# A change to a kernel

A Trainium2 kernel in raw Bass. Each change is traced through the code before it is run; then its result is given, and at the end why.

## The inputs

From the reference program:

~~~python
kernel_name = 'mk_gnn_preln_d2_gnn_r32_7ff68d'
~~~

The reference program's inputs, by name, type and shape:

~~~text
x: float32 [256, 512]
src: int32 [4352]
dst: int32 [4352]
L0_gnn_W: float32 [512, 512]
L0_gnn_b: float32 [512]
L0_gnn_diffusion_weights: float32 [4]
L1_gnn_W1: float32 [512, 2048]
L1_gnn_b1: float32 [2048]
L1_gnn_W2: float32 [2048, 512]
L1_gnn_b2: float32 [512]
~~~

## The kernel

This version passes the check below. Parts that the changes do not touch are left out, as marked.

~~~python
from contextlib import ExitStack
import concourse.bass as bass
from concourse import mybir
F32 = mybir.dt.float32
F32R = mybir.dt.float32r
BF16 = mybir.dt.bfloat16
I32 = mybir.dt.int32
ALU = mybir.AluOpType
ACT = mybir.ActivationFunctionType
AX = mybir.AxisListType
P = 128
EPS = 1e-5
NORM_FLOOR = 1e-12
GROUP = 64
TINY = 1e-30
def gnn_block(nc, x, src, dst, w, b, dw, w1, b1, w2, b2, out):
    N, D = x.shape
    E = src.shape[0]
    H = w1.shape[1]
    NT = N // P
    DT = D // P
    HT = H // P
    ET = E // P
    NG = D // GROUP
    UNIT = DT * D
    UPM = H // D
    PER = D // P
    PAIRS = ET // 2
    assert ET % 2 == 0
    ONEHOTS = 4
    GROUPS = [2] * ((PAIRS - 3) // 2) + [1] * (PAIRS - (PAIRS - 3) // 2 * 2)
    HALF = D // 2
    ZR = 3
    UNITS = 1 + 2 * UPM
    RAW = 3
    SLOTS = UNITS - 2
    slot = [u if u < SLOTS else u - SLOTS for u in range(UNITS)]
    with ExitStack() as ctx:
        def sb(name, shape, dt=F32):
            return ctx.enter_context(nc.sbuf_tensor(name, shape, dt))
        def sem(name):
            return ctx.enter_context(nc.semaphore(name))
        raw = sb("raw", [P, RAW, DT, D])
        wt_hi = sb("wt_hi", [P, SLOTS, DT, D], F32R)
        wt_lo = sb("wt_lo", [P, SLOTS, DT, D], F32R)
        x_sb = sb("x_sb", [P, NT, D])
        work = sb("work", [P, NT, D])
        temp = sb("temp", [P, NT, D])
        feat_hi = sb("feat_hi", [P, DT, N], F32R)
        feat_lo = sb("feat_lo", [P, DT, N], F32R)
        node_hi = sb("node_hi", [P, NT, D], F32R)
        node_lo = sb("node_lo", [P, NT, D], F32R)
        z_sb = sb("z_sb", [P, ZR, N])
        z_hi = sb("z_hi", [P, ZR, N], F32R)
        z_lo = sb("z_lo", [P, ZR, N], F32R)
        onehots = sb("onehots", [P, ONEHOTS, 2, N, 2], BF16)
        count_t = sb("count_t", [P, NT, N])
        both = temp[:, 1, :].rearrange("p (t n) -> p t n", n=N)
        m_t = sb("m_t", [P, NT, N], F32R)
        s_adj = sb("s_adj", [P, NT, N], F32R)
        poly_hi = sb("poly_hi", [P, NT, N], F32R)
        poly_lo = sb("poly_lo", [P, NT, N], F32R)
        b_hi = sb("b_hi", [P, NT, N], F32R)
        b_lo = sb("b_lo", [P, NT, N], F32R)
        column = sb("column", [P, N, 2], BF16)
        row = sb("row", [P, NT])
        eye = sb("eye", [P, NT, N])
        ones_r = sb("ones_r", [P, P], F32R)
        wi_hi = sb("wi_hi", [P, 3, P], F32R)
        wi_lo = sb("wi_lo", [P, 3, P], F32R)
# ... lines 71 to 84 left out
        dw_sb = sb("dw_sb", [P, 4])
# ... lines 86 to 88 left out
        minus_half = sb("minus_half", [P, NT])
        rstd = sb("rstd", [P, NT])
        shift = sb("shift", [P, NT])
        stats2 = sb("stats2", [P, NT, 6])
        mean_var2 = sb("mean_var2", [P, NT, 2])
        root2, inv2, inv2_dinv, newton_a, newton_b, scale2, shift2 = (
            sb(n, [P, NT]) for n in ("root2", "inv2", "inv2_dinv", "newton_a", "newton_b", "scale2",
                                     "shift2"))
        row_sum = sb("row_sum", [P, NT])
        r_inv = sb("r_inv", [P, NT])
        r_w3 = sb("r_w3", [P, NT])
        deg = sb("deg", [P, NT])
        dinv = sb("dinv", [P, NT])
        dinv_eye = work[:, 1, 0:N].rearrange("p (t n) -> p t n", n=P)
        dinv_row = sb("dinv_row", [P, N])
        norm = sb("norm", [P, 6, NT, NG])
        tiny = sb("tiny", [P, 1])
        eps = sb("eps", [P, 1])
        floor_scale = sb("floor_scale", [P, NT])
        deg_root = sb("deg_root", [P, NT])
        ps = [ctx.enter_context(nc.psum_tensor(f"bank{i}", [P, 512], F32)) for i in range(8)]
        ps_count = [ps[0], ps[1]]
        ps_h0t = [ps[2], ps[3]]
        ps_bias1 = ps[6][:, 0:HT]
        ps_q = [ps[4], ps[5]]
        ps_tr = [ps[6], ps[7]]
        ps_kp = [ps[2], ps[3]]
        ps_b = [ps[0], ps[1]]
        ps_deg = [ps[2][:, 384:386], ps[3][:, 384:386]]
        ps_dinv = ps[2][:, 0:N]
        ps_bq = [ps[6], ps[7]]
        ps_agg = [ps[0], ps[1], ps[2], ps[3]]
        ps_z = [ps[6], ps[7], ps[0]]
        ps_v = [ps[2], ps[3]]
        ps_out = [ps[4], ps[5]]
        ps_deg_root = ps[5][0:1, 0:N]
        ident = eye[:, 0, 0:P]
        w_eye = temp[:, 1, 0:3 * P].rearrange("p (k n) -> p k n", n=P)
        edges_in, dw_in, bias0_in, bias1_in, bias2_in = (
            sem(n) for n in ("edges_in", "dw_in", "bias0_in", "bias1_in", "bias2_in"))
        x_in = [sem(f"x_in{t}") for t in range(NT)]
        unit_in = [sem(f"unit_in{u}") for u in range(UNITS)]
        stored = sem("stored")
        w_eye_done = sem("w_eye_done")
        iota_done, consts_done, rstd_done, dinv_done, m_t_done, bias0_lo_done, bias2_lo_done = (
            sem(n) for n in ("iota_done", "consts_done", "rstd_done", "dinv_done", "m_t_done", "bias0_lo_done",
                             "bias2_lo_done"))
        deg_root_done, floor_scale_done = (
            sem(n) for n in ("deg_root_done", "floor_scale_done"))
        hi_done = [sem(f"hi_done{u}") for u in range(UNITS)]
        lo_done = [sem(f"lo_done{u}") for u in range(UNITS)]
        table_ready = sem("table_ready")
        count_t_done = [sem(f"count_t_done{t}") for t in range(NT)]
        poly_hi_done = [sem(f"poly_hi_done{t}") for t in range(NT)]
        h0_done, bias0_hi_done, bias1_done, h0t_hi_done, wi_hi_done = (
            sem(n) for n in ("h0_done", "bias0_hi_done", "bias1_done", "h0t_hi_done", "wi_hi_done"))
        b_hi_done, q_hi_done, relu_done, dinv_row_done, deg_root_hi_done, bias2_hi_done = (
            sem(n) for n in ("b_hi_done", "q_hi_done", "relu_done", "dinv_row_done", "deg_root_hi_done",
                             "bias2_hi_done"))
        root2_done, h1_hi_done, agg_hi_done, z_done, v_hi_done, square_done, root3_done = (
            sem(n) for n in ("root2_done", "h1_hi_done", "agg_hi_done", "z_done", "v_hi_done", "square_done",
                             "root3_done"))
        eye_done, var_done, shift_done, onehot_done, h0t_lo_done, s_done, r_done = (
            sem(n) for n in ("eye_done", "var_done", "shift_done", "onehot_done", "h0t_lo_done", "s_done", "r_done"))
        wi_lo_done, poly_lo_done, b_lo_done, q_lo_done, deg_done, dinv_eye_done = (
            sem(n) for n in ("wi_lo_done", "poly_lo_done", "b_lo_done", "q_lo_done", "deg_done", "dinv_eye_done"))
        x1_done, var2_done, shift2_done, h1_lo_done, agg_done, diag_r_done = (
            sem(n) for n in ("x1_done", "var2_done", "shift2_done", "h1_lo_done", "agg_done", "diag_r_done"))
        z_hi_done, z_lo_done, v_lo_done, sum_done, scaled_done, deg_root_lo_done, dve_own = (
            sem(n) for n in ("z_hi_done", "z_lo_done", "v_lo_done", "sum_done", "scaled_done",
                             "deg_root_lo_done", "dve_own"))
        tile_done = [sem(f"tile_done{t}") for t in range(NT)]
        agg_lo_done = [sem(f"agg_lo_done{c}") for c in range(DT)]
        counted, h0t_ps_done, bias1_ps_done, tr_ps_done, kp_ps_done, b_ps_done, q_ps_done = (
            sem(n) for n in ("counted", "h0t_ps_done", "bias1_ps_done", "tr_ps_done", "kp_ps_done", "b_ps_done",
                             "q_ps_done"))
        deg_ps_done, dinv_ps_done, deg_root_ps_done, bq_ps_done, agg_ps_done, z_ps_done, z_used, v_ps_done, out_ps_done = (
            sem(n) for n in ("deg_ps_done", "dinv_ps_done", "deg_root_ps_done", "bq_ps_done", "agg_ps_done", "z_ps_done", "z_used",
                             "v_ps_done", "out_ps_done"))
# ... lines 168 to 172 left out
        def unit_dram(u):
            return w_rows if u == 0 else w1_rows[u - 1] if u <= UPM else w2_rows[u - 1 - UPM]
        def w_part(part, c):
            return part[:, slot[0], c, :]
        def w1_part(part, c, j):
            return part[:, slot[1 + j // PER], c, (j % PER) * P:(j % PER + 1) * P]
        def w2_part(part, j):
            return part[:, slot[1 + UPM + j // PER], j % PER, :]
        def work_feat(c):
            return work[:].rearrange("p t d -> p (t d)")[:, c * N:(c + 1) * N]
        def agg_lo(eng, unit, c):
            eng.wait_ge(agg_hi_done, c + 1)
            unit.tensor_tensor(feat_lo[:, c, :], work_feat(c), feat_hi[:, c, :].bitcast(F32),
                               ALU.subtract).then_inc(agg_lo_done[c], 1)
        def split_waits(eng, u, part_done):
            if u == UNITS - 2:
                eng.wait_ge(q_ps_done, NT)
            if u == UNITS - 1:
                eng.wait_ge(z_ps_done, PER)
# ... lines 192 to 207 left out
        def _(pool):
            nc.gpsimd.iota(column[:], [[1, N], [0, 2]], base=0, channel_multiplier=0,
                           allow_small_or_imprecise_dtypes=True).then_inc(iota_done, 1)
            nc.gpsimd.iota(row[:], [[P, NT]], base=0, channel_multiplier=1,
                           allow_small_or_imprecise_dtypes=True).then_inc(iota_done, 1)
            nc.gpsimd.memset(minus_half[:], -0.5).then_inc(consts_done, 1)
            nc.gpsimd.memset(ones_r[:].bitcast(F32), 1.0).then_inc(consts_done, 1)
            nc.gpsimd.memset(tiny[:], TINY).then_inc(consts_done, 1)
            nc.gpsimd.memset(eps[:], EPS).then_inc(consts_done, 1)
            pool.wait_ge(dw_in, 16)
            pool.wait_ge(eye_done, NT)
            for k in range(3):
                nc.gpsimd.tensor_scalar(w_eye[:, k, :], ident, dw_sb[:, k:k + 1], 0.0, ALU.mult,
# ... lines 221 to 224 left out
            def split_lo(u, c):
                pool.wait_ge(hi_done[u], c + 1)
                split_waits(pool, u, lo_done)
                nc.gpsimd.tensor_tensor(wt_lo[:, slot[u], c, :], raw[:, u % RAW, c, :],
                                        wt_hi[:, slot[u], c, :].bitcast(F32), ALU.subtract).then_inc(lo_done[u], 1)
# ... lines 230 to 235 left out
            nc.gpsimd.tensor_tensor(bias0_lo, bias0, bias0_hi.bitcast(F32),
                                    ALU.subtract).then_inc(bias0_lo_done, 1)
            for c in range(DT):
                split_lo(1, c)
            pool.wait_ge(eye_done, NT)
            for t in range(NT):
                pool.wait_ge(count_t_done[t], 1)
                nc.gpsimd.tensor_tensor(m_t[:, t, :], count_t[:, t, :], eye[:, t, :], ALU.add).then_inc(m_t_done, 1)
            pool.wait_ge(deg_done, NT)
            nc.gpsimd.tensor_tensor(dinv[:], deg[:], minus_half[:], ALU.pow).then_inc(dinv_done, 1)
            pool.wait_ge(dinv_done, 1)
            nc.gpsimd.tensor_tensor(deg_root[:], deg[:], dinv[:], ALU.mult).then_inc(deg_root_done, 1)
            nc.gpsimd.tensor_scalar(floor_scale[:], dinv[:], 1.0 / NORM_FLOOR, 0.0, ALU.mult,
                                    ALU.add).then_inc(floor_scale_done, 1)
            for c in range(2):
                split_lo(3, c)
            pool.wait_ge(bias2_hi_done, 1)
            nc.gpsimd.tensor_tensor(bias2_lo, bias2[:], bias2_hi.bitcast(F32), ALU.subtract).then_inc(bias2_lo_done, 1)
            for c in range(2, DT):
                split_lo(3, c)
            for c in range(2):
                split_lo(4, c)
# ... lines 258 to 269 left out
        def _(act):
# ... lines 271 to 275 left out
            def split_hi(u, c):
                if c == 0:
                    act.wait_ge(unit_in[u], 16)
                    split_waits(act, u, hi_done)
                nc.scalar.activation(wt_hi[:, slot[u], c, :], raw[:, u % RAW, c, :], ACT.Copy).then_inc(hi_done[u], 1)
            act.wait_ge(consts_done, 2)
            nc.scalar.activation(ready[:], ones_r[:, 0:1].bitcast(F32), ACT.Sqrt).then_inc(table_ready, 1)
            act.wait_ge(w_eye_done, 3)
            nc.scalar.activation(wi_hi[:], w_eye, ACT.Copy).then_inc(wi_hi_done, 1)
            for c in range(2):
                split_hi(0, c)
# ... lines 287 to 302 left out
            act.wait_ge(bias1_ps_done, 1)
            nc.scalar.activation(bias1[:], ps_bias1, ACT.Copy).then_inc(bias1_done, 1)
            act.wait_ge(counted, PAIRS)
            nc.scalar.activation(count_t[:, 0, :], ps_count[0][:, 0:N], ACT.Copy).then_inc(count_t_done[0], 1)
            def q_hi(t):
                act.wait_ge(q_ps_done, t + 1)
                nc.scalar.activation(node_hi[:, t, :], ps_q[t][:], ACT.Copy).then_inc(q_hi_done, 1)
            act.wait_ge(r_done, 1)
            nc.scalar.activation(poly_hi[:, 0, :], s_adj[:, 0, :].bitcast(F32), ACT.Copy,
                                 scale=r_w3[:, 0:1]).then_inc(poly_hi_done[0], 1)
            q_hi(0)
            split_hi(2, 2)
            for t in range(NT):
# ... lines 316 to 332 left out
            split_hi(3, 2)
            act.wait_ge(deg_root_ps_done, 1)
            nc.scalar.activation(deg_root_hi, ps_deg_root, ACT.Copy).then_inc(deg_root_hi_done, 1)
            act.wait_ge(consts_done, 4)
            act.wait_ge(var2_done, 1)
            nc.scalar.activation(root2[:], mean_var2[:, :, 1], ACT.Sqrt, bias=eps[:]).then_inc(root2_done, 1)
            split_hi(3, 3)
            for t in range(NT):
                act.wait_ge(shift2_done, 1)
                for k in range(2):
                    at = slice(k * HALF, (k + 1) * HALF)
# ... lines 344 to 379 left out
        def _(dve):
            own = [0]
            def mine(ins):
                own[0] += 1
                ins.then_inc(dve_own, 1)
                return own[0]
            def after(ins):
                dve.wait_ge(dve_own, mine(ins))
            def split_lo(u, c):
                dve.wait_ge(hi_done[u], c + 1)
                nc.vector.tensor_tensor(wt_lo[:, slot[u], c, :], raw[:, u % RAW, c, :],
                                        wt_hi[:, slot[u], c, :].bitcast(F32), ALU.subtract).then_inc(lo_done[u], 1)
            dve.wait_ge(iota_done, 2)
            for t in range(NT):
                nc.vector.tensor_scalar(eye[:, t, :], column[:, :, 0], row[:, t:t + 1], None, ALU.is_equal).then_inc(eye_done, 1)
            dve.wait_ge(edges_in, 32)
            after(nc.vector.tensor_copy(edge_b[:].rearrange("p q s e -> p s q e"),
                                        edge_i[:].rearrange("p s (q e) -> p s q e", e=2)))
            def onehot(g):
                q, n = sum(GROUPS[:g]), GROUPS[g]
                if q + n > ONEHOTS:
                    dve.wait_ge(counted, q + n - ONEHOTS)
                full = [P, 2 * n, N, 2]
                nc.vector.tensor_tensor(
                    onehots[:, q % ONEHOTS:q % ONEHOTS + n].rearrange("p q s v e -> p (q s) v e"),
                    edge_b[:, q:q + n].rearrange("p q s e -> p (q s) e").unsqueeze(2).broadcast_to(full),
                    column[:].unsqueeze(1).broadcast_to(full), ALU.is_equal).then_inc(onehot_done, n)
# ... lines 407 to 422 left out
            for k in range(2):
                dve.wait_ge(h0t_hi_done, k + 1)
                nc.vector.tensor_tensor(feat_lo[:, 2 * k:2 * k + 2, :], ps_h0t[k][:].rearrange("p (c n) -> p c n", n=N),
                                        feat_hi[:, 2 * k:2 * k + 2, :].bitcast(F32), ALU.subtract).then_inc(h0t_lo_done, 1)
            dve.wait_ge(counted, PAIRS)
            nc.vector.tensor_copy(count_t[:, 1, :], ps_count[1][:, 0:N]).then_inc(count_t_done[1], 1)
            for t in range(NT):
                dve.wait_ge(tr_ps_done, t + 1)
                dve.wait_ge(count_t_done[t], 1)
                n_both = mine(nc.vector.tensor_tensor(both[:, t, :], ps_tr[t][:, 0:N], count_t[:, t, :], ALU.add))
            for t in range(NT):
                dve.wait_ge(dve_own, n_both - NT + 1 + t)
                nc.vector.scalar_tensor_tensor(out=s_adj[:, t, :], in0=both[:, t, :], scalar=1.0,
                                               in1=eye[:, t, :], op0=ALU.min, op1=ALU.add,
                                               accum_out=row_sum[:, t:t + 1]).then_inc(s_done, 1)
            dve.wait_ge(s_done, NT)
            after(nc.vector.reciprocal(r_inv[:], row_sum[:]))
            nc.vector.tensor_scalar(r_w3[:], r_inv[:], dw_sb[:, 3:4], None, ALU.mult).then_inc(r_done, 1)
            dve.wait_ge(r_done, 1)
            nc.vector.tensor_scalar(poly_hi[:, 1, :], s_adj[:, 1, :].bitcast(F32), r_w3[:, 1:2], None,
                                    ALU.mult).then_inc(poly_hi_done[1], 1)
            for t in range(NT):
                dve.wait_ge(poly_hi_done[t], 1)
                nc.vector.scalar_tensor_tensor(out=poly_lo[:, t, :], in0=s_adj[:, t, :].bitcast(F32),
                                               scalar=r_w3[:, t:t + 1], in1=poly_hi[:, t, :].bitcast(F32),
                                               op0=ALU.mult, op1=ALU.subtract).then_inc(poly_lo_done, 1)
            for t in range(NT):
                nc.vector.tensor_scalar(diag_r[:, t, :], ident, row_sum[:, t:t + 1], None, ALU.mult).then_inc(diag_r_done, 1)
            def q_lo(t):
                dve.wait_ge(q_hi_done, t + 1)
                nc.vector.tensor_tensor(node_lo[:, t, :], ps_q[t][:], node_hi[:, t, :].bitcast(F32),
                                        ALU.subtract).then_inc(q_lo_done, 1)
            q_lo(0)
            for t in range(NT):
                dve.wait_ge(poly_hi_done[t], 2)
                nc.vector.scalar_tensor_tensor(out=poly_lo[:, t, :], in0=ps_kp[t][:, 0:N], scalar=r_inv[:, t:t + 1],
                                               in1=poly_hi[:, t, :].bitcast(F32), op0=ALU.mult,
# ... lines 460 to 474 left out
            def x1(t):
                dve.wait_ge(relu_done, t + 1)
                nc.vector.tensor_tensor(x_sb[:, t, :], temp[:, t, :], x_sb[:, t, :], ALU.add).then_inc(x1_done, 1)
            def x1_stats(t):
                dve.wait_ge(x1_done, t + 1)
                return mine(nc.vector.bn_stats(stats2[:, t, :], x_sb[:, t, :]))
            def x1_norm(t):
                dve.wait_ge(shift2_done, 1)
                return mine(nc.vector.tensor_scalar(temp[:, t, :], x_sb[:, t, :], scale2[:, t:t + 1],
                                                    shift2[:, t:t + 1], ALU.mult, ALU.add))
            def h1_lo(t, n_norm):
                dve.wait_ge(dve_own, n_norm)
                for k in range(2):
                    at = slice(k * HALF, (k + 1) * HALF)
                    dve.wait_ge(h1_hi_done, 2 * t + k + 1)
                    nc.vector.scalar_tensor_tensor(out=node_lo[:, t, at], in0=temp[:, t, at], scalar=0.0,
                                                   in1=node_hi[:, t, at].bitcast(F32), op0=ALU.max,
                                                   op1=ALU.subtract).then_inc(h1_lo_done, 1)
            for t in range(NT):
                x1(t)
                n_stats = x1_stats(t)
            for t in range(NT):
                dve.wait_ge(dve_own, n_stats - NT + 1 + t)
                last = nc.vector.bn_aggr(mean_var2[:, t, :], stats2[:, t, :])
                if t < NT - 1:
                    n_moments = mine(last)
            last.then_inc(var2_done, 1)
            dve.wait_ge(deg_root_hi_done, 1)
            nc.vector.tensor_tensor(deg_root_lo, ps_deg_root, deg_root_hi.bitcast(F32),
                                    ALU.subtract).then_inc(deg_root_lo_done, 1)
            mean2, var2 = mean_var2[:, :, 0], mean_var2[:, :, 1]
            dve.wait_ge(root2_done, 1)
            after(nc.vector.reciprocal(inv2[:], root2[:]))
            dve.wait_ge(dve_own, n_moments)
            dve.wait_ge(var2_done, 1)
            n_a = mine(nc.vector.scalar_tensor_tensor(out=newton_a[:], in0=var2, scalar=EPS, in1=inv2[:],
                                                      op0=ALU.add, op1=ALU.mult))
            n_d = mine(nc.vector.tensor_tensor(inv2_dinv[:], inv2[:], dinv[:], ALU.mult))
            dve.wait_ge(dve_own, n_a)
            n_b = mine(nc.vector.scalar_tensor_tensor(out=newton_b[:], in0=newton_a[:], scalar=-0.5, in1=inv2[:],
                                                      op0=ALU.mult, op1=ALU.mult))
            dve.wait_ge(dve_own, max(n_b, n_d))
            after(nc.vector.scalar_tensor_tensor(out=scale2[:], in0=newton_b[:], scalar=1.5, in1=inv2_dinv[:],
                                                 op0=ALU.add, op1=ALU.mult))
            nc.vector.scalar_tensor_tensor(out=shift2[:], in0=mean2, scalar=-1.0, in1=scale2[:],
                                           op0=ALU.mult, op1=ALU.mult).then_inc(shift2_done, 1)
            n_norm0 = x1_norm(0)
            n_norm1 = x1_norm(1)
# ... lines 523 to 565 left out
        def _(pe):
            def product(bank, terms, done=None, start=True, stop=True):
                for i, (stationary, moving) in enumerate(terms):
                    last = nc.tensor.matmul(bank, stationary, moving, start=start and i == 0,
                                            stop=stop and i == len(terms) - 1)
                if done is not None:
                    last.then_inc(done, 1)
            def q_terms(t):
                at = slice(t * P, (t + 1) * P)
                return ([(feat_hi[:, c, at], w_part(wt_hi, c)) for c in range(DT)]
                        + [(feat_hi[:, c, at], w_part(wt_lo, c)) for c in range(DT)]
                        + [(ones_r[0:1, :], bias0_hi), (ones_r[0:1, :], bias0_lo)]
                        + [(feat_lo[:, c, at], w_part(wt_hi, c)) for c in range(DT)])
            terms = [q_terms(t) for t in range(NT)]
            LAST = len(terms[0])
            def q_part(t, first, end):
                product(ps_q[t][:], terms[t][first:end], q_ps_done if end == LAST else None, start=first == 0,
                        stop=end == LAST)
            for q in range(PAIRS):
                pe.wait_ge(onehot_done, q + 1)
                for e in range(2):
                    for s in range(NT):
# ... lines 588 to 608 left out
            q_part(0, 4, 8)
            pe.wait_ge(bias1_done, 1)
            for t in range(NT):
                for s in range(NT):
                    pe.wait_ge(count_t_done[s], 1)
                    last = nc.tensor.transpose(ps_tr[t][:, s * P:(s + 1) * P], count_t[:, s, t * P:(t + 1) * P], ident)
                last.then_inc(tr_ps_done, 1)
            pe.wait_ge(consts_done, 2)
            pe.wait_ge(bias0_lo_done, 1)
            pe.wait_ge(h0t_lo_done, 2)
            q_part(0, 8, LAST)
            def times_wi(banks, k, start):
                for m in range(NT):
                    for part in (wi_hi, wi_lo):
                        nc.tensor.matmul(banks[m][:, 0:N], part[:, k, :], s_adj[:, m, :], start=start and part is wi_hi,
                                         stop=False, skip_group_check=True)
            def times_poly(banks, poly_count, done):
                for c in range(NT):
                    pe.wait_ge(poly_lo_done, poly_count + c + 1)
                    for m in range(NT):
                        at = slice(m * P, (m + 1) * P)
                        for part in (poly_hi, poly_lo):
                            last = nc.tensor.matmul(banks[m][:, 0:N], s_adj[:, c, at], part[:, c, :], start=False,
                                                    stop=c == NT - 1 and part is poly_lo, skip_group_check=True)
                        if c == NT - 1:
                            last.then_inc(done, 1)
# ... lines 635 to 644 left out
                    nc.tensor.matmul(ps_b[m][:, m * P:(m + 1) * P], part[:, 0, :], diag_r[:, m, :], start=False,
                                     stop=False, skip_group_check=True)
            q_part(1, 8, 10)
            times_poly(ps_b, NT, b_ps_done)
            q_part(1, 10, LAST)
            pe.wait_ge(m_t_done, NT)
            for t in range(NT):
                product(ps_deg[t], [(m_t[:, s, t * P:(t + 1) * P], ones_r[:, 0:2]) for s in range(NT)], deg_ps_done)
            pe.wait_ge(b_lo_done, NT)
            pe.wait_ge(q_lo_done, NT)
            for t in range(NT):
                at = slice(t * P, (t + 1) * P)
                product(ps_bq[t][:], [(l[:, s, at], r[:, s, :]) for s in range(NT)
                                      for l, r in ((b_hi, node_hi), (b_lo, node_hi), (b_hi, node_lo))], bq_ps_done)
            pe.wait_ge(dinv_eye_done, NT)
            for t in range(NT):
                last = nc.tensor.matmul(ps_dinv[:, t * P:(t + 1) * P], ones_r[:].bitcast(F32), dinv_eye[:, t, :],
# ... lines 662 to 664 left out
            for t in range(NT):
                last = nc.tensor.matmul(ps_deg_root[:, t * P:(t + 1) * P], deg_root[:, t:t + 1], ident, start=True,
                                        stop=True)
            last.then_inc(deg_root_ps_done, 1)
            pe.wait_ge(deg_root_lo_done, 1)
            pe.wait_ge(bias2_lo_done, 1)
            for t in range(NT):
                at = slice(t * P, (t + 1) * P)
# ... lines 673 to 678 left out
                    product(ps_agg[c][:, 0:N], [(part[:, s, c * P:(c + 1) * P], m_t[:, s, :])
                                                for part in (node_hi, node_lo)],
                            agg_ps_done if s == NT - 1 else None, start=s == 0, stop=s == NT - 1)
            def hidden(j):
                pe.wait_ge(lo_done[1 + j // PER], DT)
                if j >= ZR:
                    pe.wait_ge(z_done, j - ZR + 1)
                for c in range(DT):
                    if j == 0:
                        pe.wait_ge(agg_lo_done[c], 1)
                    product(ps_z[j % ZR][:, 0:N], [(w1_part(l, c, j), r[:, c, :]) for l, r in
                                                   ((wt_hi, feat_hi), (wt_hi, feat_lo), (wt_lo, feat_hi))],
                            z_ps_done if c == DT - 1 else None, start=c == 0, stop=c == DT - 1)
            def project(j, t, done=None):
                pe.wait_ge(z_lo_done, j + 1)
                pe.wait_ge(lo_done[1 + UPM + j // PER], j % PER + 1)
                at = slice(t * P, (t + 1) * P)
                product(ps_v[t][:], [(l[:, j % ZR, at], w2_part(r, j))
                                     for l, r in ((z_hi, wt_hi), (z_lo, wt_hi), (z_hi, wt_lo))],
                        done, start=j == 0, stop=j == HT - 1)
            LAG = 2
            for j in range(HT):
                hidden(j)
                if j >= LAG:
                    project(j - LAG, 0)
                    project(j - LAG, 1, z_used)
            for t in range(NT):
                for j in range(HT - LAG, HT):
                    project(j, t, v_ps_done if j == HT - 1 else None)
# ... lines 708 to 714 left out
_INS = ['x', 'src', 'dst', 'L0_gnn_W', 'L0_gnn_b', 'L0_gnn_diffusion_weights', 'L1_gnn_W1', 'L1_gnn_b1', 'L1_gnn_W2',
        'L1_gnn_b2']
def kernel(**inputs):
# ... lines 718 to 723 left out
    for name in _INS:
        a = _np.ascontiguousarray(inputs[name])
        arrays[f"in_{name}"] = a
        args.append(nc.dram_tensor(f"in_{name}", a.shape, _mybir.dt.from_np(a.dtype), kind="ExternalInput").ap())
    out = nc.dram_tensor("out", inputs['x'].shape, _mybir.dt.float32, kind="ExternalOutput").ap()
# ... lines 729 to 732 left out
~~~

## The check

Each version is built for the chip and then run in the instruction-level simulator with its race detector on. The run must end, and the outputs must be finite and agree with the reference within bounds. A version can fail by a data race, a semaphore race, a deadlock, NaN or inf, wrong values, a read of memory that it has not written, or a refusal by the build. The simulator fills memory that was never written with NaN and refuses most reads of bytes that still belong to an earlier tile.

## Change 1, to the kernel above

~~~diff
--- before.py
+++ after.py
@@ -31,6 +31,8 @@
     GROUPS = [2] * ((PAIRS - 3) // 2) + [1] * (PAIRS - (PAIRS - 3) // 2 * 2)
     HALF = D // 2
     ZR = 3
+    WARM_START = 38
+    WARM_NORM = 24
     UNITS = 1 + 2 * UPM
     RAW = 3
     SLOTS = UNITS - 2
@@ -54,8 +56,7 @@
         z_hi = sb("z_hi", [P, ZR, N], F32R)
         z_lo = sb("z_lo", [P, ZR, N], F32R)
         onehots = sb("onehots", [P, ONEHOTS, 2, N, 2], BF16)
-        count_t = sb("count_t", [P, NT, N])
-        both = temp[:, 1, :].rearrange("p (t n) -> p t n", n=N)
+        count_r = sb("count_r", [P, NT, N], F32R)
         m_t = sb("m_t", [P, NT, N], F32R)
         s_adj = sb("s_adj", [P, NT, N], F32R)
         poly_hi = sb("poly_hi", [P, NT, N], F32R)
@@ -64,7 +65,8 @@
         b_lo = sb("b_lo", [P, NT, N], F32R)
         column = sb("column", [P, N, 2], BF16)
         row = sb("row", [P, NT])
-        eye = sb("eye", [P, NT, N])
+        eye_r = sb("eye_r", [P, NT, N], F32R)
+        eye = eye_r[:].bitcast(F32)
         ones_r = sb("ones_r", [P, P], F32R)
         wi_hi = sb("wi_hi", [P, 3, P], F32R)
         wi_lo = sb("wi_lo", [P, 3, P], F32R)
@@ -91,19 +93,18 @@
         shift = sb("shift", [P, NT])
         stats2 = sb("stats2", [P, NT, 6])
         mean_var2 = sb("mean_var2", [P, NT, 2])
-        root2, inv2, inv2_dinv, newton_a, newton_b, scale2, shift2 = (
-            sb(n, [P, NT]) for n in ("root2", "inv2", "inv2_dinv", "newton_a", "newton_b", "scale2",
-                                     "shift2"))
+        var_eps2, rstd2, scale2, shift2 = (
+            sb(n, [P, NT]) for n in ("var_eps2", "rstd2", "scale2", "shift2"))
         row_sum = sb("row_sum", [P, NT])
         r_inv = sb("r_inv", [P, NT])
-        r_w3 = sb("r_w3", [P, NT])
+        r_w3, r_w3_lo = (sb(n, [P, NT]) for n in ("r_w3", "r_w3_lo"))
+        r_w3_hi = sb("r_w3_hi", [P, NT], F32R)
         deg = sb("deg", [P, NT])
         dinv = sb("dinv", [P, NT])
         dinv_eye = work[:, 1, 0:N].rearrange("p (t n) -> p t n", n=P)
         dinv_row = sb("dinv_row", [P, N])
         norm = sb("norm", [P, 6, NT, NG])
         tiny = sb("tiny", [P, 1])
-        eps = sb("eps", [P, 1])
         floor_scale = sb("floor_scale", [P, NT])
         deg_root = sb("deg_root", [P, NT])
         ps = [ctx.enter_context(nc.psum_tensor(f"bank{i}", [P, 512], F32)) for i in range(8)]
@@ -113,16 +114,17 @@
         ps_q = [ps[4], ps[5]]
         ps_tr = [ps[6], ps[7]]
         ps_kp = [ps[2], ps[3]]
-        ps_b = [ps[0], ps[1]]
+        ps_b = [ps[6], ps[7]]
         ps_deg = [ps[2][:, 384:386], ps[3][:, 384:386]]
         ps_dinv = ps[2][:, 0:N]
-        ps_bq = [ps[6], ps[7]]
+        ps_bq = [ps[0], ps[1]]
         ps_agg = [ps[0], ps[1], ps[2], ps[3]]
         ps_z = [ps[6], ps[7], ps[0]]
         ps_v = [ps[2], ps[3]]
         ps_out = [ps[4], ps[5]]
         ps_deg_root = ps[5][0:1, 0:N]
         ident = eye[:, 0, 0:P]
+        ident_r = eye_r[:, 0, 0:P]
         w_eye = temp[:, 1, 0:3 * P].rearrange("p (k n) -> p k n", n=P)
         edges_in, dw_in, bias0_in, bias1_in, bias2_in = (
             sem(n) for n in ("edges_in", "dw_in", "bias0_in", "bias1_in", "bias2_in"))
@@ -130,24 +132,25 @@
         unit_in = [sem(f"unit_in{u}") for u in range(UNITS)]
         stored = sem("stored")
         w_eye_done = sem("w_eye_done")
-        iota_done, consts_done, rstd_done, dinv_done, m_t_done, bias0_lo_done, bias2_lo_done = (
-            sem(n) for n in ("iota_done", "consts_done", "rstd_done", "dinv_done", "m_t_done", "bias0_lo_done",
+        iota_done, consts_done, rstd_done, dinv_done, rstd2_done, bias0_lo_done, bias2_lo_done = (
+            sem(n) for n in ("iota_done", "consts_done", "rstd_done", "dinv_done", "rstd2_done", "bias0_lo_done",
                              "bias2_lo_done"))
         deg_root_done, floor_scale_done = (
             sem(n) for n in ("deg_root_done", "floor_scale_done"))
         hi_done = [sem(f"hi_done{u}") for u in range(UNITS)]
         lo_done = [sem(f"lo_done{u}") for u in range(UNITS)]
         table_ready = sem("table_ready")
-        count_t_done = [sem(f"count_t_done{t}") for t in range(NT)]
+        count_done = [sem(f"count_done{t}") for t in range(NT)]
         poly_hi_done = [sem(f"poly_hi_done{t}") for t in range(NT)]
         h0_done, bias0_hi_done, bias1_done, h0t_hi_done, wi_hi_done = (
             sem(n) for n in ("h0_done", "bias0_hi_done", "bias1_done", "h0t_hi_done", "wi_hi_done"))
         b_hi_done, q_hi_done, relu_done, dinv_row_done, deg_root_hi_done, bias2_hi_done = (
             sem(n) for n in ("b_hi_done", "q_hi_done", "relu_done", "dinv_row_done", "deg_root_hi_done",
                              "bias2_hi_done"))
-        root2_done, h1_hi_done, agg_hi_done, z_done, v_hi_done, square_done, root3_done = (
-            sem(n) for n in ("root2_done", "h1_hi_done", "agg_hi_done", "z_done", "v_hi_done", "square_done",
+        h1_hi_done, agg_hi_done, z_done, v_hi_done, square_done, root3_done = (
+            sem(n) for n in ("h1_hi_done", "agg_hi_done", "z_done", "v_hi_done", "square_done",
                              "root3_done"))
+        ones_done, m_t_done, r_hi_done = (sem(n) for n in ("ones_done", "m_t_done", "r_hi_done"))
         eye_done, var_done, shift_done, onehot_done, h0t_lo_done, s_done, r_done = (
             sem(n) for n in ("eye_done", "var_done", "shift_done", "onehot_done", "h0t_lo_done", "s_done", "r_done"))
         wi_lo_done, poly_lo_done, b_lo_done, q_lo_done, deg_done, dinv_eye_done = (
@@ -211,9 +214,7 @@
             nc.gpsimd.iota(row[:], [[P, NT]], base=0, channel_multiplier=1,
                            allow_small_or_imprecise_dtypes=True).then_inc(iota_done, 1)
             nc.gpsimd.memset(minus_half[:], -0.5).then_inc(consts_done, 1)
-            nc.gpsimd.memset(ones_r[:].bitcast(F32), 1.0).then_inc(consts_done, 1)
             nc.gpsimd.memset(tiny[:], TINY).then_inc(consts_done, 1)
-            nc.gpsimd.memset(eps[:], EPS).then_inc(consts_done, 1)
             pool.wait_ge(dw_in, 16)
             pool.wait_ge(eye_done, NT)
             for k in range(3):
@@ -237,10 +238,6 @@
                                     ALU.subtract).then_inc(bias0_lo_done, 1)
             for c in range(DT):
                 split_lo(1, c)
-            pool.wait_ge(eye_done, NT)
-            for t in range(NT):
-                pool.wait_ge(count_t_done[t], 1)
-                nc.gpsimd.tensor_tensor(m_t[:, t, :], count_t[:, t, :], eye[:, t, :], ALU.add).then_inc(m_t_done, 1)
             pool.wait_ge(deg_done, NT)
             nc.gpsimd.tensor_tensor(dinv[:], deg[:], minus_half[:], ALU.pow).then_inc(dinv_done, 1)
             pool.wait_ge(dinv_done, 1)
@@ -251,6 +248,8 @@
                 split_lo(3, c)
             pool.wait_ge(bias2_hi_done, 1)
             nc.gpsimd.tensor_tensor(bias2_lo, bias2[:], bias2_hi.bitcast(F32), ALU.subtract).then_inc(bias2_lo_done, 1)
+            pool.wait_ge(var2_done, 1)
+            nc.gpsimd.tensor_tensor(rstd2[:], var_eps2[:], minus_half[:], ALU.pow).then_inc(rstd2_done, 1)
             for c in range(2, DT):
                 split_lo(3, c)
             for c in range(2):
@@ -278,7 +277,7 @@
                     act.wait_ge(unit_in[u], 16)
                     split_waits(act, u, hi_done)
                 nc.scalar.activation(wt_hi[:, slot[u], c, :], raw[:, u % RAW, c, :], ACT.Copy).then_inc(hi_done[u], 1)
-            act.wait_ge(consts_done, 2)
+            act.wait_ge(ones_done, 1)
             nc.scalar.activation(ready[:], ones_r[:, 0:1].bitcast(F32), ACT.Sqrt).then_inc(table_ready, 1)
             act.wait_ge(w_eye_done, 3)
             nc.scalar.activation(wi_hi[:], w_eye, ACT.Copy).then_inc(wi_hi_done, 1)
@@ -303,13 +302,13 @@
             act.wait_ge(bias1_ps_done, 1)
             nc.scalar.activation(bias1[:], ps_bias1, ACT.Copy).then_inc(bias1_done, 1)
             act.wait_ge(counted, PAIRS)
-            nc.scalar.activation(count_t[:, 0, :], ps_count[0][:, 0:N], ACT.Copy).then_inc(count_t_done[0], 1)
+            nc.scalar.activation(count_r[:, 0, :], ps_count[0][:, 0:N], ACT.Copy).then_inc(count_done[0], 1)
             def q_hi(t):
                 act.wait_ge(q_ps_done, t + 1)
                 nc.scalar.activation(node_hi[:, t, :], ps_q[t][:], ACT.Copy).then_inc(q_hi_done, 1)
-            act.wait_ge(r_done, 1)
+            act.wait_ge(r_hi_done, 1)
             nc.scalar.activation(poly_hi[:, 0, :], s_adj[:, 0, :].bitcast(F32), ACT.Copy,
-                                 scale=r_w3[:, 0:1]).then_inc(poly_hi_done[0], 1)
+                                 scale=r_w3_hi[:, 0:1].bitcast(F32)).then_inc(poly_hi_done[0], 1)
             q_hi(0)
             split_hi(2, 2)
             for t in range(NT):
@@ -333,9 +332,6 @@
             split_hi(3, 2)
             act.wait_ge(deg_root_ps_done, 1)
             nc.scalar.activation(deg_root_hi, ps_deg_root, ACT.Copy).then_inc(deg_root_hi_done, 1)
-            act.wait_ge(consts_done, 4)
-            act.wait_ge(var2_done, 1)
-            nc.scalar.activation(root2[:], mean_var2[:, :, 1], ACT.Sqrt, bias=eps[:]).then_inc(root2_done, 1)
             split_hi(3, 3)
             for t in range(NT):
                 act.wait_ge(shift2_done, 1)
@@ -389,9 +385,10 @@
                 dve.wait_ge(hi_done[u], c + 1)
                 nc.vector.tensor_tensor(wt_lo[:, slot[u], c, :], raw[:, u % RAW, c, :],
                                         wt_hi[:, slot[u], c, :].bitcast(F32), ALU.subtract).then_inc(lo_done[u], 1)
+            nc.vector.memset(ones_r[:].bitcast(F32), 1.0).then_inc(ones_done, 1)
             dve.wait_ge(iota_done, 2)
             for t in range(NT):
-                nc.vector.tensor_scalar(eye[:, t, :], column[:, :, 0], row[:, t:t + 1], None, ALU.is_equal).then_inc(eye_done, 1)
+                nc.vector.tensor_scalar(eye_r[:, t, :], column[:, :, 0], row[:, t:t + 1], None, ALU.is_equal).then_inc(eye_done, 1)
             dve.wait_ge(edges_in, 32)
             after(nc.vector.tensor_copy(edge_b[:].rearrange("p q s e -> p s q e"),
                                         edge_i[:].rearrange("p s (q e) -> p s q e", e=2)))
@@ -425,27 +422,24 @@
                 nc.vector.tensor_tensor(feat_lo[:, 2 * k:2 * k + 2, :], ps_h0t[k][:].rearrange("p (c n) -> p c n", n=N),
                                         feat_hi[:, 2 * k:2 * k + 2, :].bitcast(F32), ALU.subtract).then_inc(h0t_lo_done, 1)
             dve.wait_ge(counted, PAIRS)
-            nc.vector.tensor_copy(count_t[:, 1, :], ps_count[1][:, 0:N]).then_inc(count_t_done[1], 1)
+            nc.vector.tensor_copy(count_r[:, 1, :], ps_count[1][:, 0:N]).then_inc(count_done[1], 1)
             for t in range(NT):
                 dve.wait_ge(tr_ps_done, t + 1)
-                dve.wait_ge(count_t_done[t], 1)
-                n_both = mine(nc.vector.tensor_tensor(both[:, t, :], ps_tr[t][:, 0:N], count_t[:, t, :], ALU.add))
-            for t in range(NT):
-                dve.wait_ge(dve_own, n_both - NT + 1 + t)
-                nc.vector.scalar_tensor_tensor(out=s_adj[:, t, :], in0=both[:, t, :], scalar=1.0,
+                nc.vector.scalar_tensor_tensor(out=s_adj[:, t, :], in0=ps_tr[t][:, 0:N], scalar=1.0,
                                                in1=eye[:, t, :], op0=ALU.min, op1=ALU.add,
                                                accum_out=row_sum[:, t:t + 1]).then_inc(s_done, 1)
             dve.wait_ge(s_done, NT)
             after(nc.vector.reciprocal(r_inv[:], row_sum[:]))
-            nc.vector.tensor_scalar(r_w3[:], r_inv[:], dw_sb[:, 3:4], None, ALU.mult).then_inc(r_done, 1)
-            dve.wait_ge(r_done, 1)
-            nc.vector.tensor_scalar(poly_hi[:, 1, :], s_adj[:, 1, :].bitcast(F32), r_w3[:, 1:2], None,
+            nc.vector.tensor_scalar(r_w3_hi[:], r_inv[:], dw_sb[:, 3:4], None, ALU.mult).then_inc(r_hi_done, 1)
+            n_w3 = mine(nc.vector.tensor_scalar(r_w3[:], r_inv[:], dw_sb[:, 3:4], None, ALU.mult))
+            dve.wait_ge(r_hi_done, 1)
+            nc.vector.tensor_scalar(poly_hi[:, 1, :], s_adj[:, 1, :].bitcast(F32), r_w3_hi[:, 1:2].bitcast(F32), None,
                                     ALU.mult).then_inc(poly_hi_done[1], 1)
-            for t in range(NT):
-                dve.wait_ge(poly_hi_done[t], 1)
-                nc.vector.scalar_tensor_tensor(out=poly_lo[:, t, :], in0=s_adj[:, t, :].bitcast(F32),
-                                               scalar=r_w3[:, t:t + 1], in1=poly_hi[:, t, :].bitcast(F32),
-                                               op0=ALU.mult, op1=ALU.subtract).then_inc(poly_lo_done, 1)
+            dve.wait_ge(dve_own, n_w3)
+            after(nc.vector.tensor_tensor(r_w3_lo[:], r_w3[:], r_w3_hi[:].bitcast(F32), ALU.subtract))
+            for t in range(NT):
+                nc.vector.tensor_scalar(poly_lo[:, t, :], s_adj[:, t, :].bitcast(F32), r_w3_lo[:, t:t + 1], None,
+                                        ALU.mult).then_inc(poly_lo_done, 1)
             for t in range(NT):
                 nc.vector.tensor_scalar(diag_r[:, t, :], ident, row_sum[:, t:t + 1], None, ALU.mult).then_inc(diag_r_done, 1)
             def q_lo(t):
@@ -453,6 +447,9 @@
                 nc.vector.tensor_tensor(node_lo[:, t, :], ps_q[t][:], node_hi[:, t, :].bitcast(F32),
                                         ALU.subtract).then_inc(q_lo_done, 1)
             q_lo(0)
+            for t in range(NT):
+                dve.wait_ge(count_done[t], 1)
+                nc.vector.tensor_tensor(m_t[:, t, :], ps_count[t][:, 0:N], eye[:, t, :], ALU.add).then_inc(m_t_done, 1)
             for t in range(NT):
                 dve.wait_ge(poly_hi_done[t], 2)
                 nc.vector.scalar_tensor_tensor(out=poly_lo[:, t, :], in0=ps_kp[t][:, 0:N], scalar=r_inv[:, t:t + 1],
@@ -479,9 +476,8 @@
                 dve.wait_ge(x1_done, t + 1)
                 return mine(nc.vector.bn_stats(stats2[:, t, :], x_sb[:, t, :]))
             def x1_norm(t):
-                dve.wait_ge(shift2_done, 1)
-                return mine(nc.vector.tensor_scalar(temp[:, t, :], x_sb[:, t, :], scale2[:, t:t + 1],
-                                                    shift2[:, t:t + 1], ALU.mult, ALU.add))
+                return mine(nc.vector.tensor_scalar(temp[:, t, :], x_sb[:, t, :], mean_var2[:, t, 0:1],
+                                                    scale2[:, t:t + 1], ALU.subtract, ALU.mult))
             def h1_lo(t, n_norm):
                 dve.wait_ge(dve_own, n_norm)
                 for k in range(2):
@@ -495,28 +491,16 @@
                 n_stats = x1_stats(t)
             for t in range(NT):
                 dve.wait_ge(dve_own, n_stats - NT + 1 + t)
-                last = nc.vector.bn_aggr(mean_var2[:, t, :], stats2[:, t, :])
-                if t < NT - 1:
-                    n_moments = mine(last)
-            last.then_inc(var2_done, 1)
+                n_moments = mine(nc.vector.bn_aggr(mean_var2[:, t, :], stats2[:, t, :]))
+            dve.wait_ge(dve_own, n_moments)
+            nc.vector.tensor_scalar(var_eps2[:], mean_var2[:, :, 1], EPS, None, ALU.add).then_inc(var2_done, 1)
             dve.wait_ge(deg_root_hi_done, 1)
             nc.vector.tensor_tensor(deg_root_lo, ps_deg_root, deg_root_hi.bitcast(F32),
                                     ALU.subtract).then_inc(deg_root_lo_done, 1)
-            mean2, var2 = mean_var2[:, :, 0], mean_var2[:, :, 1]
-            dve.wait_ge(root2_done, 1)
-            after(nc.vector.reciprocal(inv2[:], root2[:]))
-            dve.wait_ge(dve_own, n_moments)
-            dve.wait_ge(var2_done, 1)
-            n_a = mine(nc.vector.scalar_tensor_tensor(out=newton_a[:], in0=var2, scalar=EPS, in1=inv2[:],
-                                                      op0=ALU.add, op1=ALU.mult))
-            n_d = mine(nc.vector.tensor_tensor(inv2_dinv[:], inv2[:], dinv[:], ALU.mult))
-            dve.wait_ge(dve_own, n_a)
-            n_b = mine(nc.vector.scalar_tensor_tensor(out=newton_b[:], in0=newton_a[:], scalar=-0.5, in1=inv2[:],
-                                                      op0=ALU.mult, op1=ALU.mult))
-            dve.wait_ge(dve_own, max(n_b, n_d))
-            after(nc.vector.scalar_tensor_tensor(out=scale2[:], in0=newton_b[:], scalar=1.5, in1=inv2_dinv[:],
-                                                 op0=ALU.add, op1=ALU.mult))
-            nc.vector.scalar_tensor_tensor(out=shift2[:], in0=mean2, scalar=-1.0, in1=scale2[:],
+            dve.wait_ge(rstd2_done, 1)
+            n_scale = mine(nc.vector.tensor_tensor(scale2[:], rstd2[:], dinv[:], ALU.mult))
+            dve.wait_ge(dve_own, n_scale)
+            nc.vector.scalar_tensor_tensor(out=shift2[:], in0=mean_var2[:, :, 0], scalar=-1.0, in1=scale2[:],
                                            op0=ALU.mult, op1=ALU.mult).then_inc(shift2_done, 1)
             n_norm0 = x1_norm(0)
             n_norm1 = x1_norm(1)
@@ -581,6 +565,11 @@
             def q_part(t, first, end):
                 product(ps_q[t][:], terms[t][first:end], q_ps_done if end == LAST else None, start=first == 0,
                         stop=end == LAST)
+            def keep_warm(bank, count):
+                for _ in range(count):
+                    nc.tensor.matmul(bank[:, 0:P], ones_r[:], ones_r[:], start=True, stop=True)
+            pe.wait_ge(ones_done, 1)
+            keep_warm(ps_q[0], WARM_START)
             for q in range(PAIRS):
                 pe.wait_ge(onehot_done, q + 1)
                 for e in range(2):
@@ -609,11 +598,14 @@
             q_part(0, 4, 8)
             pe.wait_ge(bias1_done, 1)
             for t in range(NT):
+                pe.wait_ge(count_done[t], 1)
+                nc.tensor.matmul(ps_tr[t][:, 0:N], ident_r, count_r[:, t, :], start=True, stop=False,
+                                 skip_group_check=True)
                 for s in range(NT):
-                    pe.wait_ge(count_t_done[s], 1)
-                    last = nc.tensor.transpose(ps_tr[t][:, s * P:(s + 1) * P], count_t[:, s, t * P:(t + 1) * P], ident)
+                    pe.wait_ge(count_done[s], 1)
+                    last = nc.tensor.matmul(ps_tr[t][:, s * P:(s + 1) * P], count_r[:, s, t * P:(t + 1) * P], ident_r,
+                                            start=False, stop=s == NT - 1, skip_group_check=True)
                 last.then_inc(tr_ps_done, 1)
-            pe.wait_ge(consts_done, 2)
             pe.wait_ge(bias0_lo_done, 1)
             pe.wait_ge(h0t_lo_done, 2)
             q_part(0, 8, LAST)
@@ -650,12 +642,14 @@
             pe.wait_ge(m_t_done, NT)
             for t in range(NT):
                 product(ps_deg[t], [(m_t[:, s, t * P:(t + 1) * P], ones_r[:, 0:2]) for s in range(NT)], deg_ps_done)
-            pe.wait_ge(b_lo_done, NT)
-            pe.wait_ge(q_lo_done, NT)
-            for t in range(NT):
-                at = slice(t * P, (t + 1) * P)
-                product(ps_bq[t][:], [(l[:, s, at], r[:, s, :]) for s in range(NT)
-                                      for l, r in ((b_hi, node_hi), (b_lo, node_hi), (b_hi, node_lo))], bq_ps_done)
+            for s in range(NT):
+                pe.wait_ge(b_lo_done, s + 1)
+                pe.wait_ge(q_lo_done, s + 1)
+                for t in range(NT):
+                    at = slice(t * P, (t + 1) * P)
+                    product(ps_bq[t][:], [(l[:, s, at], r[:, s, :]) for l, r in
+                                          ((b_hi, node_hi), (b_lo, node_hi), (b_hi, node_lo))],
+                            bq_ps_done if s == NT - 1 else None, start=s == 0, stop=s == NT - 1)
             pe.wait_ge(dinv_eye_done, NT)
             for t in range(NT):
                 last = nc.tensor.matmul(ps_dinv[:, t * P:(t + 1) * P], ones_r[:].bitcast(F32), dinv_eye[:, t, :],
@@ -666,6 +660,7 @@
                 last = nc.tensor.matmul(ps_deg_root[:, t * P:(t + 1) * P], deg_root[:, t:t + 1], ident, start=True,
                                         stop=True)
             last.then_inc(deg_root_ps_done, 1)
+            keep_warm(ps_z[0], WARM_NORM)
             pe.wait_ge(deg_root_lo_done, 1)
             pe.wait_ge(bias2_lo_done, 1)
             for t in range(NT):
@@ -679,16 +674,19 @@
                     product(ps_agg[c][:, 0:N], [(part[:, s, c * P:(c + 1) * P], m_t[:, s, :])
                                                 for part in (node_hi, node_lo)],
                             agg_ps_done if s == NT - 1 else None, start=s == 0, stop=s == NT - 1)
+            def hidden_high(j, c):
+                product(ps_z[j % ZR][:, 0:N], [(w1_part(part, c, j), feat_hi[:, c, :]) for part in (wt_hi, wt_lo)],
+                        start=c == 0, stop=False)
+            def hidden_low(j, c):
+                product(ps_z[j % ZR][:, 0:N], [(w1_part(wt_hi, c, j), feat_lo[:, c, :])],
+                        z_ps_done if c == DT - 1 else None, start=False, stop=c == DT - 1)
             def hidden(j):
                 pe.wait_ge(lo_done[1 + j // PER], DT)
-                if j >= ZR:
-                    pe.wait_ge(z_done, j - ZR + 1)
+                pe.wait_ge(z_done, j - ZR + 1)
                 for c in range(DT):
-                    if j == 0:
-                        pe.wait_ge(agg_lo_done[c], 1)
-                    product(ps_z[j % ZR][:, 0:N], [(w1_part(l, c, j), r[:, c, :]) for l, r in
-                                                   ((wt_hi, feat_hi), (wt_hi, feat_lo), (wt_lo, feat_hi))],
-                            z_ps_done if c == DT - 1 else None, start=c == 0, stop=c == DT - 1)
+                    hidden_high(j, c)
+                for c in range(DT):
+                    hidden_low(j, c)
             def project(j, t, done=None):
                 pe.wait_ge(z_lo_done, j + 1)
                 pe.wait_ge(lo_done[1 + UPM + j // PER], j % PER + 1)
@@ -696,12 +694,21 @@
                 product(ps_v[t][:], [(l[:, j % ZR, at], w2_part(r, j))
                                      for l, r in ((z_hi, wt_hi), (z_lo, wt_hi), (z_hi, wt_lo))],
                         done, start=j == 0, stop=j == HT - 1)
+            pe.wait_ge(lo_done[1], DT)
+            for c in range(DT):
+                pe.wait_ge(agg_hi_done, c + 1)
+                for j in range(ZR):
+                    hidden_high(j, c)
+            for j in range(ZR):
+                for c in range(DT):
+                    pe.wait_ge(agg_lo_done[c], 1)
+                    hidden_low(j, c)
             LAG = 2
-            for j in range(HT):
-                hidden(j)
-                if j >= LAG:
-                    project(j - LAG, 0)
-                    project(j - LAG, 1, z_used)
+            for j in range(LAG, HT):
+                if j >= ZR:
+                    hidden(j)
+                project(j - LAG, 0)
+                project(j - LAG, 1, z_used)
             for t in range(NT):
                 for j in range(HT - LAG, HT):
                     project(j, t, v_ps_done if j == HT - 1 else None)
~~~

### Trace

1. Diff in order.
 - Constants `WARM_START = 38`, `WARM_NORM = 24`.
 - `count_t`/`both` become `count_r` (F32R); `eye` becomes a bitcast of `eye_r`.
 - The `root2`/Newton tensors become `var_eps2`, `rstd2`; `r_w3_hi`, `r_w3_lo` are new; `eps` goes.
 - `ps_b` moves from banks 0,1 to 6,7, and `ps_bq` from 6,7 to 0,1.
 - Semaphores `ones_done`, `count_done`, `r_hi_done`, `rstd2_done` are new; `root2_done` goes.
 - Pool loses two memsets and `m_t`, and gains the `rstd2` pow.
 - ACT loses `root2` and its `consts_done` 4 wait.
 - DVE gains the `ones_r` memset, `m_t` and the `r_w3` split; its second normalisation is shorter.
 - PE gains `keep_warm`, builds count plus transpose in `ps_tr`, runs bq with s outermost, and splits `hidden` into high and low.

2. `consts_done` now reaches only 2 (`minus_half`, `tiny`). The visible waits for 2 and 4 are removed or replaced by `ones_done`. Could an unseen line wait for more? That cannot be read here; no printed line does.

3. Who orders `minus_half` before Pool's two printed pow reads, and `tiny` before its users? The old chain ran through `consts_done`. Now `w_eye_done` is raised by Pool instructions behind both memsets; ACT runs `act.wait_ge(w_eye_done, 3)` before any `split_hi`, and Pool's `split_lo(1, c)` waits `hi_done[1]`. This needs a later Pool increment to cover earlier memsets. The Trainium skill says a Q7 core starts an instruction after finishing its own share of the previous one, and that completion waits for all eight cores. So the third `w_eye` completion follows every core's memset share. The chain closes before `dinv` and `rstd2`; ACT inherits it for `tiny`.

4. `ones_r`: the DVE memset raises `ones_done`. PE waits for 1 before its first matmul, ACT before `ready`. Later users sit behind those waits. The bytes are 1.0, written through the same F32 view as before.

5. `keep_warm(ps_q[0], 38)` writes bank 4 columns 0..127 with start and stop set. No other engine reads bank 4 until `q_ps_done`, and `q_part(0, 0, ...)` opens with start. Closed.

6. `ps_tr`, t=0, bank 6. `bias1_done` is waited, so the ACT read of `ps_bias1` has ended. The first matmul, `ident_r` with `count_r[:, 0, :]`, has start and writes 256 columns, setting their bits. Then s=0 adds into columns 0..127 and s=1 into 128..255 with start=False. The value is count + count transposed, what `both` held. For t=1, bank 7, likewise. Operands are both F32R; small integer counts and 0/1 survive rounding. `count_done[0]` comes from ACT, `count_done[1]` from DVE, and each is waited. DVE reads one PSUM input plus SBUF `eye`, which is legal.

7. Bank move of `ps_b`. Does its start meet DVE still reading `ps_tr`? The matmuls consume `s_adj`, which those reads produce, and the earlier kp work uses both tiles, so both reads precede. The exact `s_done` wait on PE is left out.

8. Bank move of `ps_bq` to 0,1. Their readers are ACT's `count_r` tile 0, DVE's tile 1 and now `m_t`. `m_t` for t=0 waits `count_done[0]`, so ACT and DVE do not meet on bank 0. PE does `wait_ge(m_t_done, NT)` ahead of the deg products and bq. With `ps_b` gone from 0,1, nothing on PE writes those banks between. Closed.

9. bq loops: s=0 opens both banks, s=1 closes both, with waits `b_lo_done` s+1 and `q_lo_done` s+1. The two groups are in different banks, so start in one leaves the other's bits. After s=1, all `b_lo` reads of banks 6,7 are done, so `keep_warm(ps_z[0], 24)` on bank 6 is safe.

10. `r_w3`: `r_w3_hi` is the rounded product. `s_adj` holds 0, 1 or 2, so `poly_hi` is exact, and `poly_lo` is `s_adj` times the remainder. `r_hi_done` covers the ACT and DVE reads of `r_w3_hi`; `n_w3` covers `r_w3`; `after` covers `r_w3_lo`. `r_inv` completed before through `after`. No printed wait on `r_done` remains.

11. Normalisation. `n_moments` is now the last `bn_aggr`, waited before `var_eps2`. `var2_done` goes to Pool, which raises `rstd2_done`; DVE forms `scale2`, waits `n_scale`, forms `shift2`. `x1_norm` reads `mean_var2` and `scale2`, both waited, so dropping its `shift2_done` wait is harmless. (x - mean)*scale2 equals the old form up to rounding, and the high/low split absorbs the difference. `dinv` precedes `rstd2` behind Pool's own `dinv_done` wait.

12. Can Pool's new `var2_done` wait close a cycle? Before it, Pool issues `deg_root`, `floor_scale`, two `split_lo(3)` parts and `bias2_lo`; PE and DVE need those and get them. `var2` is issued on DVE before its `deg_root_hi_done` wait. ACT's `split_hi(3, 2)` and `(3, 3)` precede its `shift2_done` wait and need nothing behind Pool's wait in the printed lines. No cycle appears.

13. `m_t` on DVE sits after `q_lo(0)`, whose producers (PE `q_part(0, 8, LAST)`, ACT `q_hi(0)`) do not need `m_t`; PE first needs it at deg, after b.

14. Hidden prologue: c=0 writes banks 6, 7 and 0 for j=0,1,2 after only `agg_hi_done` 1. Bank 0 is also `ps_agg[0]`: is its read over? `agg_lo` reads `work_feat(c)` after `agg_hi_done` alone, so that semaphore already has to cover the evacuation into `work_feat`; the producing lines are left out. On that basis the bank is free. Banks 6,7 were freed in step 9.

15. Accumulation: per j, start at c=0 high, then adds, stop at low c=3. The three groups use distinct banks. `z_ps_done` rises 1, 2, 3 in j order. Main loop: j=2 projects 0; j=3 runs `hidden(3)` waiting `z_done` 1, then projects 1; the last j is HT-1. The old order of projections is kept. `split_waits` for the last unit still needs `z_ps_done` at PER, raised after the final use of unit 1's slot.

16. `both` no longer overlays `temp`; `w_eye` there is read into `wi_hi`/`wi_lo`, whose matmuls precede relu's writes to `temp` through bq. Closed.

17. No fault is found. The riskiest new access is `hidden_high(2, 0)` into bank 0, closed by `pe.wait_ge(agg_hi_done, c + 1)`; the residual risk is in left-out waits on `consts_done` or `r_done`. The forecast is a pass.

Verdict before the run: it passes the check (chance of passing: 84 in 100).

### Result

The version failed with a data race.

~~~text
RaceCondition: Single-core race (core 0)
READ(poly_hi) without proper synchronization with prior op WRITE(poly_hi) which is Activation instruction #25, but this READ is only synchronized with Activation instructions through #24.
Prior Instruction I-225 : ACT Activation wait:S[r_hi_done]>=1 out=[dt.float32r@poly_hi_set:[[512, 128], [1, 256]]] in=[dt.float32@s_adj_set:[[512, 128], [1, 256]], 0, dt.float32@r_w3_hi_set:[[2, 128], [1, 1]], 0] func=ActivationFunctionType.Copy  update:S[poly_hi_done0]++1
Current Instruction I-780 :  PE Matmult wait:S[poly_lo_done]>=1 out=[dt.float32@bank2_set:[[512, 128], [1, 256]]] in=[dt.float32r@poly_hi_set:[[512, 128], [1, 256]], dt.float32r@s_adj_set:[[512, 128], [1, 128]]] start_tensor_calc=False stop_tensor_calc=False tile_size=(128, 128) tile_position=(0, 0) 
~~~

## Trying a fix

The message pairs ACT instruction #25 (I-225), which writes `poly_hi[:, 0, :]` and raises `poly_hi_done0`, with PE's Matmult I-780, which reads that tile into bank2 after `poly_lo_done` >= 1 and is ordered behind ACT only through #24. That matmul is the first one in `times_poly`, whose only wait is `poly_lo_done`. The old first round of `poly_lo` subtracted `poly_hi` and ran `dve.wait_ge(poly_hi_done[t], 1)`, so its increment carried ACT's write to PE. Change 1 computes `poly_lo` from `s_adj` and `r_w3_lo` and drops that wait, so DVE can raise `poly_lo_done` while ACT still writes. PE, the reader, has to wait for `poly_hi_done[c]` itself; restoring the DVE wait would tie `poly_lo` to a tile it no longer reads. The second round of `poly_lo` still waits for 2.

~~~diff
--- before.py
+++ after.py
@@ -617,4 +617,5 @@
             def times_poly(banks, poly_count, done):
                 for c in range(NT):
+                    pe.wait_ge(poly_hi_done[c], poly_count // NT + 1)
                     pe.wait_ge(poly_lo_done, poly_count + c + 1)
                     for m in range(NT):
~~~

Each `times_poly` read of `poly_hi[:, c, :]` now follows its writer. The printed call with `poly_count` NT waits for 2, which DVE's second round already requires; the left-out first call likely passes 0 and waits for 1. Neither first write needs a PE result behind this wait, so no cycle arises. The remaining risk is a later race hidden by this one, in the bank moves, the hidden prologue or left-out lines. Chance of passing: 86 in 100.

The patched version passed the check.

The run confirms that the added wait closes the race, and the check found no second fault behind it; the patched version was not run on a chip. The patch cures the fault, since PE now waits for the writers of `poly_hi` in the first round. In the second round its wait for 2 repeats what DVE's increment already carries. The change stays whole. That the left-out first call passes 0 was marked likely, since the call is not printed, but the message bears it out: I-780 waits for `poly_lo_done` >= 1, which is `poly_count + c + 1` with both at 0.

## Why change 1 failed

The rule, from the message and from the Trainium skill's architecture page, is that engines are ordered only by semaphores. Before the change, DVE's own read of `poly_hi` forced it to wait for ACT, and its later increment passed that order on to PE. With the read gone, nothing did. A chip is exposed too: if ACT runs late, PE multiplies stale `poly_hi` (not run).

The trace in hindsight. Step 10 failed. It said "`r_hi_done` covers the ACT and DVE reads of `r_w3_hi`" and checked the inputs of the split, never the PE read of its product `poly_hi[:, 0, :]`. It did not list the removed `dve.wait_ge(poly_hi_done[t], 1)`. Asking what `poly_lo_done` still implies at the printed `times_poly` would have shown the gap.

Step 14 left out that PE formerly reached bank 0 for the hidden products only after all of `agg_lo_done`; it leaned on what `agg_hi_done` "already has to cover". The patched version leaves those lines alone and passes, so the simulator found no fault there. Step 17 was false as well: "No fault is found" rested on step 10, and it named `hidden_high(2, 0)` as the riskiest access instead of the first polynomial pass. The trace named no fault at all.

To carry over. When a producer stops reading another engine's result and its wait goes with that read, find every consumer that relied on the producer's semaphore to cover that other write too, and check that it is still ordered behind the writer, by a wait of its own or through another chain of waits.
